# A change to a kernel

A Trainium2 kernel in raw Bass. Each change is traced through the code before it is run; then its result is given, and at the end why.

## The inputs

From the reference program:

~~~python
kernel_name = 'mk_flamingo_gated_d1_seqx_r2_6b4097'
~~~

The reference program's inputs, by name, type and shape:

~~~text
x: float32 [16, 224, 512]
ctx_768: float32 [16, 750, 384]
mask_BxS2_bk0: bool [16, 750]
g_xattn: float32 [1]
g_ffn: float32 [1]
L0_xattn_W_q: float32 [512, 512]
L0_xattn_W_k: float32 [384, 512]
L0_xattn_W_v: float32 [384, 512]
L0_xattn_W_o: float32 [512, 512]
L0_xattn_b_o: float32 [512]
L0_ffn_w1: float32 [2048, 512]
L0_ffn_b1: float32 [2048]
L0_ffn_w2: float32 [512, 2048]
L0_ffn_b2: float32 [512]
~~~

## The kernel

This version passes the check below. Parts that the changes do not touch are left out, as marked.

~~~python
from contextlib import ExitStack
import concourse.bass as bass
from concourse import mybir
from concourse.alu_op_type import AluOpType as ALU
ACT = mybir.ActivationFunctionType
AX = mybir.AxisListType
F32 = mybir.dt.float32
F16 = mybir.dt.float16
BF16 = mybir.dt.bfloat16
U8 = mybir.dt.uint8
NB = 16
TQ = 224
HT = TQ // 2
D = 512
KD = D // 128
J = 750
CH = J // 2
NT = 6
KT = J // NT
CD = 384
KC = CD // 128
H = 8
DH = 64
NP = H // 2
NU = 2 * H
F = 2048
KF = F // 128
NF = F // 512
PROBS = 4
WCH = 1024
NW = D * F // 128 // WCH
STAGES = 3
WS = 64.0
QSCALE = -(DH ** -0.5) / WS
BIG = 1e30
MAGIC = 12582912.0
QMAX = 127.0
EPS = 1e-5
CLIP = 1e-5
STAGE = {}
for _k in ("LC", "LX", "N1", "XN"):
    STAGE[_k] = 2
for _k in ("LM", "CX", "XT", "Q", "QL", "V", "K", "KL", "MB"):
    STAGE[_k] = 1
for _k in ("S", "E", "R", "T", "PV", "PL", "LR", "XB"):
    STAGE[_k] = 0
for _k in ("O", "L2", "L3", "L4", "XQ", "F1", "GE", "GS", "GM", "G2", "GI", "G3", "HT", "F2"):
    STAGE[_k] = -1
STAGE["PW"] = "projection weights"
STAGE["WA"] = "weight sums"
STAGE["WG"] = STAGE["WM"] = STAGE["WQ"] = "weight rounding"
STAGE_OF_ITEM = {("S", 0): 1, ("S", 1): 1, ("E", 0): 1, ("E", 1): 1, ("R", 0): 1, ("PV", NP - 1): -1,
                 ("PL", NP - 1): -1}
def stage(kind, n):
    return STAGE_OF_ITEM.get((kind, n), STAGE[kind])
SLOTS = [
    [("S", 2), ("R", 1), ("PV", 3), ("T", 0), ("LM", 0), ("PL", 3), ("XT", 0), ("E", 2), ("XT", 1), ("CX", 0),
     ("CX", 1)],
    [("S", 3), ("R", 2), ("T", 1), ("CX", 2), ("O", 0), ("Q", 0), ("LX", 0), ("PW", 0), ("E", 3), ("QL", 0),
     ("L2", 0)],
    [("S", 4), ("R", 3), ("T", 2), ("O", 1), ("LC", 0), ("L3", 0), ("E", 4), ("K", 0), ("L4", 0), ("KL", 0),
     ("PW", 1)],
    [("S", 5), ("R", 4), ("T", 3), ("K", 1), ("V", 0), ("E", 5), ("KL", 1), ("L2", 1)],
    [("S", 6), ("R", 5), ("XQ", 0), ("PV", 0), ("T", 4), ("F1", 0), ("E", 6), ("PL", 0), ("F1", 1), ("L3", 1),
     ("LR", 0)],
    [("S", 7), ("R", 6), ("T", 5), ("F1", 2), ("F1", 3), ("E", 7), ("GE", 0), ("L4", 1), ("V", 1), ("N1", 0)],
    [("S", 8), ("R", 7), ("T", 6), ("K", 2), ("XQ", 1), ("E", 8), ("KL", 2), ("GM", 0), ("Q", 1), ("QL", 1),
     ("XN", 0), ("PW", 2), ("PW", 3)],
    [("S", 9), ("R", 8), ("T", 7), ("V", 2), ("GS", 0), ("E", 9), ("K", 3), ("KL", 3), ("G2", 0)],
    [("S", 10), ("R", 9), ("PV", 1), ("T", 8), ("GI", 0), ("V", 3), ("E", 10), ("PL", 1)],
    [("S", 11), ("R", 10), ("T", 9), ("G3", 0), ("K", 4), ("F1", 4), ("E", 11), ("KL", 4), ("F1", 5),
     ("XB", 0)],
    [("S", 12), ("R", 11), ("T", 10), ("HT", 0), ("HT", 1), ("F1", 6), ("F1", 7), ("E", 12), ("GE", 1),
     ("V", 4), ("XB", 1)],
    [("S", 13), ("R", 12), ("T", 11), ("V", 5), ("GM", 1), ("E", 13), ("Q", 2), ("QL", 2)],
    [("S", 14), ("R", 13), ("PV", 2), ("T", 12), ("GS", 1), ("K", 5), ("E", 14), ("KL", 5), ("PL", 2),
     ("G2", 1)],
    [("S", 15), ("R", 14), ("T", 13), ("MB", 0), ("GI", 1), ("F2", 0), ("E", 15)],
    [("S", 0), ("R", 15), ("T", 14), ("G3", 1), ("K", 6), ("E", 0), ("Q", 3), ("KL", 6), ("QL", 3)],
    [("S", 1), ("R", 0), ("T", 15), ("HT", 2), ("HT", 3), ("K", 7), ("KL", 7), ("E", 1), ("F2", 1)],
]
ITEMS = []
for _n, _slot in enumerate(SLOTS):
    ITEMS += _slot + [("WA", _n)]
    ITEMS += [("WG", 0)] if _n == 0 else [("WM", 0)] if _n == 1 else [("WQ", _n - 2)] if _n < 14 else \
        [("WQ", 2 * _n - 16), ("WQ", 2 * _n - 15)]
TAIL = [
    ("PV", 3), ("PL", 3), ("O", 0), ("L2", 0), ("O", 1), ("L3", 0), ("L4", 0), ("XQ", 0), ("F1", 0), ("F1", 1),
    ("F1", 2), ("F1", 3), ("GE", 0), ("L2", 1), ("L3", 1), ("L4", 1), ("GM", 0), ("GS", 0), ("XQ", 1),
    ("F1", 4), ("F1", 5), ("G2", 0), ("GI", 0), ("F1", 6), ("F1", 7), ("GE", 1), ("G3", 0), ("HT", 0),
    ("HT", 1), ("GM", 1), ("GS", 1), ("G2", 1), ("GI", 1), ("G3", 1), ("F2", 0), ("HT", 2), ("HT", 3),
    ("F2", 1),
]
GROUPS = [item for item in ITEMS if item[0] in ("O", "XT", "V", "XQ", "F1", "PV", "Q", "K", "HT", "F2")]
RING = 4
BANK = {item: n % RING for n, item in enumerate(GROUPS)}
PER_BATCH = {
    "scores": NU, "turned": 2 * NU, "weighted": NP, "k_proj": 2 * NP, "v_proj": NT, "x_turned": 2,
    "q_proj": NP, "o_proj": 2, "xq_turned": 2, "hidden": 2 * NF, "h_turned": 4, "ffn_out": 2,
    "row_min": NU, "recips": NU, "pt_even": NU, "k_lo": 2 * NP, "q_lo": NP, "xt_lo": 2, "attn_lo": NP,
    "x_stats": 2, "x_mean": 2, "x_norm": 2, "x2": 2, "x2_stats": 2, "x2_mean": 2, "x2_cent": 2, "x2_max": 2,
    "x2_amp": 2, "x2_scale": 2, "x2_rec": 2, "x2_mult": 2, "x2_int": 2, "xq": 2, "xq_t": 2, "h_lin": 2 * NF,
# ... lines 103 to 107 left out
}
def last_user(group, items, before):
    for g in reversed(items[:items.index(group)]):
        if BANK.get(g) == BANK[group]:
            return g, 0
    for g in reversed(before):
        if BANK.get(g) == BANK[group]:
            return g, -1
    return None, 0
READ_BY = {
    "O": lambda n: ("x2", n), "XT": lambda n: ("xt_lo", n), "V": lambda n: ("v_out", n),
    "XQ": lambda n: ("xq_t", n), "F1": lambda n: ("h_lin", n), "PV": lambda n: ("attn_lo", n),
    "Q": lambda n: ("q_lo", n), "K": lambda n: ("k_lo", n),
    "HT": lambda n: (("ht_even", "ht_odd")[n % 2], n // 2), "F2": lambda n: ("y", n),
}
FULL = (2, 1, 0, -1)
def items_of(i):
    once = {-2: "projection weights", -1: "weight sums", 0: "weight rounding"}
    return TAIL if i == NB else [item for item in ITEMS if stage(*item) == once.get(i) or
                                 stage(*item) in FULL and 0 <= i + stage(*item) < NB]
STEADY = [item for item in ITEMS if stage(*item) in FULL]
LOOP_FROM, LOOP_TO = 2, NB - 2
def build(nc, x_d, ctx_d, mask_d, gx_d, gf_d, wq_d, wk_d, wv_d, wo_d, bo_d, w1_d, b1_d, w2_d, b2_d, out_d):
    with ExitStack() as stack:
        def sb(name, shape, dt):
            return stack.enter_context(nc.sbuf_tensor(name, shape, dt))
        def psum(name, shape, dt):
            return stack.enter_context(nc.psum_tensor(name, shape, dt))
        def sem(name):
            return stack.enter_context(nc.semaphore("s_" + name))
# ... lines 138 to 142 left out
        ones = sb("ones", [128, 128], F32)
        half_neg = sb("half_neg", [128, 2], F32)
        wq = sb("wq", [128, 2, KD, D], F16)
        wk = sb("wk", [128, 2, KC, D], F16)
        wv = sb("wv", [128, 2, KC, D], F16)
        wo = sb("wo", [128, 2, KD, D], F16)
        w1 = sb("w1", [128, KD * F], BF16)
        w2 = sb("w2", [128, KF * D], BF16)
        w1v = w1[:, :].rearrange("p (k f) -> p k f", k=KD)
        w2v = w2[:, :].rearrange("p (k n) -> p k n", k=KF)
        b1 = sb("b1", [HT, F], F32)
        gbo = sb("gbo", [HT, D], F32)
        gb2 = sb("gb2", [HT, D], F32)
        gate = sb("gate", [HT, 2], F32)
        tgate = sb("tgate", [HT, 2], F32)
        gx_ws = sb("gx_ws", [HT, 1], F32)
# ... lines 159 to 161 left out
        wthr = sb("wthr", [128, 4], F32)
# ... lines 163 to 192 left out
        h_sb = sb("h_sb", [128, F], F32)
        hq = sb("hq", [128, F], BF16)
        hqt = sb("hqt", [128, KF, HT], BF16)
# ... lines 196 to 199 left out
        tail_xqt = xt[:, :, :, :].rearrange("p a k q -> p (a k q)").bitcast(BF16)[:, 0:KD * HT]\
            .rearrange("p (k q) -> p k q", q=HT)
        def ffn_buffers(i, half):
            if i_is(i, NB) and half == 1:
                return tail_h, tail_hq, tail_hqt, tail_xqt
            return h_sb, hq, hqt, xqt
        s = {name: sem(name) for name in PER_BATCH}
        d_ctx, d_mask, d_x = sem("d_ctx"), sem("d_mask"), sem("d_x")
        d_k = [sem(f"d_k{n}") for n in range(NP)]
        d_q = [sem(f"d_q{n}") for n in range(NP)]
        d_res = [sem(f"d_res{n}") for n in range(2)]
        d_out = [sem(f"d_out{n}") for n in range(2)]
        d_w = [sem(f"d_w{n}") for n in range(4)]
        d_bias = sem("d_bias")
        d_chunk = [sem(f"d_chunk{n}") for n in range(STAGES)]
        passed = sem("passed")
        consts = sem("consts")
        zeroed = sem("zeroed")
        whi = sem("whi")
        wready = sem("wready")
        gates = sem("gates")
        gscale = sem("gscale")
        gbias = sem("gbias")
        w_abs = sem("w_abs")
        w_sum = sem("w_sum")
        w_total = sem("w_total")
        w_mean = sem("w_mean")
        w_thr = sem("w_thr")
        w_neg = sem("w_neg")
        w_quant = sem("w_quant")
        def count(name, b, n):
            return b * PER_BATCH[name] + (n + 1)
        def need(eng, name, b, n):
            value = count(name, b, n)
            if not isinstance(value, int) or value > 0:
                eng.wait_ge(s[name], value)
        def need_dma(eng, sm, times, b, parity=None):
            value = (b + 1) * (16 * times) if parity is None else (b - parity) * (8 * times) + 16 * times
            if not isinstance(value, int) or value > 0:
                eng.wait_ge(sm, value)
        def settle(eng):
            eng.sem_inc(passed, 1)
        def need_bank(pe, item, i, items, before):
            last, back = last_user(item, items, before)
            if last is not None:
                name, n = READ_BY[last[0]](last[1])
                need(pe, name, i + back + stage(*last), n)
        def bodies(eng, emit):
            for i in range(-2, LOOP_FROM):
                emit(i, i % 2, items_of(i), items_of(i - 1))
            with eng.Fori(LOOP_FROM // 2, LOOP_TO // 2) as twice:
                emit(twice * 2, 0, STEADY, STEADY)
                emit(twice * 2 + 1, 1, STEADY, STEADY)
            for i in range(LOOP_TO, NB + 1):
                emit(i, i % 2, items_of(i), items_of(i - 1))
        stage_q = h_sb[:, :].rearrange("p (k n) -> p k n", k=KD)
        stage_k = xr[:, :, :, :].rearrange("p a b n -> p (a b) n")[:, 0:KC, :]
        stage_v = v_sb[:, 1, 0:KC, :]
        stage_o = pt[:, :, :, :].rearrange("p a t q -> p (a t q)")[:, 0:KD * D].rearrange("p (k n) -> p k n", k=KD)
        SPLITS = [(wq, stage_q, wq_d), (wk, stage_k, wk_d), (wv, stage_v, wv_d), (wo, stage_o, wo_d)]
        USES_W = {"Q": 1, "K": 2, "V": 3, "O": 4}
        def chunk_stage(n):
            if n % STAGES < 2:
                return h_sb[:, (n % STAGES) * WCH:(n % STAGES + 1) * WCH]
            return xr[:, 1, :, :].rearrange("p a n -> p (a n)")
        def chunk_of(w_1, w_2, n):
            return (w_1, w_2)[n // NW][:, (n % NW) * WCH:(n % NW + 1) * WCH]
        block = stack.enter_context(nc.Block())
        @block.sync
        def _(sp):
            def emit(i, par, items, before):
                for kind, n in items:
                    if kind == "PW":
                        _, staged, dram = SPLITS[n]
                        sp.dma_start(staged, dram[:, :, :]).then_inc(d_w[n], 16)
                        continue
                    if kind in ("WA", "WQ"):
                        first = 0 if n == 0 and kind == "WA" else n + STAGES - 1
                        for m in range(first, n + STAGES):
                            if kind == "WA" and m == 0:
                                sp.wait_ge(wready, 2)
                            if kind == "WA" and m >= 2 * NW:
                                sp.wait_ge(w_abs, m - STAGES + 1)
                                sp.dma_start(chunk_stage(m), chunk_of(w1_d, w2_d, m - 2 * NW))\
                                    .then_inc(d_chunk[m % STAGES], 16)
                            elif kind == "WA":
                                if m >= STAGES:
                                    sp.wait_ge(w_abs, m - STAGES + 1)
                                sp.dma_start(chunk_stage(m), chunk_of(w1_d, w2_d, m))\
                                    .then_inc(d_chunk[m % STAGES], 16)
                            elif m < 2 * NW:
                                if m == STAGES - 1:
                                    sp.wait_ge(w_abs, 2 * NW)
                                else:
                                    sp.wait_ge(w_quant, m - STAGES + 1)
                                sp.dma_start(chunk_stage(m + 2 * NW), chunk_of(w1_d, w2_d, m))\
                                    .then_inc(d_chunk[(m + 2 * NW) % STAGES], 16)
                        continue
                    if kind in ("WM", "WG"):
                        continue
                    b = i + stage(kind, n)
                    p = (par + stage(kind, n)) % 2
                    if kind == "LC":
                        need(sp, "ctx_lo", b - 1, KC - 1)
                        settle(sp)
# ... lines 305 to 309 left out
                    elif kind == "LM":
                        need(sp, "mask_bias", b - 1, 0)
                        settle(sp)
                        sp.dma_start(mask[:, :], mask_d[b, :].partition_broadcast(HT)).then_inc(d_mask, 16)
                    elif kind == "LR":
                        if i_is(i, 1):
                            sp.wait_ge(w_quant, 2 * NW)
                        need_dma(sp, d_out[p], 2, b - 2, p)
                        settle(sp)
# ... lines 319 to 328 left out
                    elif kind == "KL" and n % 2 == 1:
# ... lines 330 to 334 left out
                        for e in range(2):
                            for part in range(2):
                                sp.dma_start(k_st[part * DH:(part + 1) * DH, 2 * j + e, :],
                                             k_nat[e * DH:(e + 1) * DH, part, :]).then_inc(d_k[j], 16)
                    elif kind == "F2":
                        need(sp, "y", b, n)
                        settle(sp)
                        sp.dma_start(out_d[b, :, n, :], xr[0:HT, p, n, :]).then_inc(d_out[p], 16)
                if i_is(i, -2):
                    sp.dma_start(gate[:, 0:1], gx_d[:].partition_broadcast(HT)).then_inc(d_bias, 16)
                    sp.dma_start(gate[:, 1:2], gf_d[:].partition_broadcast(HT)).then_inc(d_bias, 16)
                    sp.dma_start(gbo[:, :], bo_d[:].partition_broadcast(HT)).then_inc(d_bias, 16)
                    sp.dma_start(gb2[:, :], b2_d[:].partition_broadcast(HT)).then_inc(d_bias, 16)
                    sp.dma_start(b1[:, :], b1_d[:].partition_broadcast(HT)).then_inc(d_bias, 16)
            bodies(sp, emit)
            for p in range(2):
                sp.wait_ge(d_out[p], 32 * (NB // 2))
        @block.tensor
        def _(pe):
            pe.wait_ge(consts, 6)
            def split_product(out, terms, tiles):
                steps = [(t, a, c) for t in range(tiles) for a, c in ((0, 0), (1, 0), (0, 1))]
                for m, (t, a, c) in enumerate(steps):
                    lhs, rhs = terms(a, c, t)
                    mm = nc.tensor.matmul(out, lhs, rhs, start=(m == 0), stop=(m == len(steps) - 1))
                return mm
            def emit(i, par, items, before):
                for kind, n in items:
                    if kind == "WM":
                        pe.wait_ge(w_sum, 1)
                        need(pe, "pt_even", 0, 1)
                        nc.tensor.matmul(ps_t[:, 0, 0:2], ones[:, :], wsum[:, :], start=True,
                                         stop=True).then_inc(w_total, 1)
                        continue
                    if kind in ("PW", "WA", "WG", "WQ"):
                        continue
                    b = i + stage(kind, n)
                    p = (par + stage(kind, n)) % 2
                    g = ps_g[BANK[kind, n]] if (kind, n) in BANK else None
                    if n == 0 and kind in USES_W and i_is(b, 0):
                        pe.wait_ge(wready, USES_W[kind])
                    if g is not None:
                        need_bank(pe, (kind, n), i, items, before)
# ... lines 378 to 386 left out
                                                      q_st[:, h, part, half * HT:(half + 1) * HT],
                                                      k_st[:, h, c * CH:(c + 1) * CH],
                                                      start=(part == 0), stop=(part == 1))
                        mm.then_inc(s["scores"], 1)
                    elif kind == "T":
                        need(pe, "probs", b, n)
                        if n == 2 and i_is(i, 0):
                            pe.wait_ge(w_mean, 1)
                        for c in range(2):
                            need(pe, ("pt_even", "pt_odd")[c], b, n - 1)
                            for t in range(NT // 2):
                                key = (c * (NT // 2) + t) * KT
                                mm = nc.tensor.transpose(ps_t[0:KT, c, t * HT:(t + 1) * HT],
# ... lines 400 to 418 left out
                    elif kind == "Q":
                        need(pe, "xt_lo", b, 1)
                        split_product(g[:, 0:TQ], lambda a, c, k: (wq[:, a, k, n * 128:(n + 1) * 128],
                                                                   xt[:, c, k, :]), KD).then_inc(s["q_proj"], 1)
                    elif kind == "K":
                        need(pe, "ctx_lo", b, KC - 1)
# ... lines 425 to 443 left out
                    elif kind == "F1":
# ... lines 445 to 447 left out
                        if n == 0 and i_is(i, 1):
                            pe.wait_ge(w_quant, 2 * NW)
                        for k in range(KD):
                            mm = nc.tensor.matmul(g[0:HT, :], xqt_h[:, k, :], w1v[:, k, f * 512:(f + 1) * 512],
# ... lines 452 to 473 left out
        def _(dve):
            dve.memset(half_neg[:, :], -0.5).then_inc(consts, 1)
            def emit(i, par, items, before):
                for kind, n in items:
                    if kind == "PW":
                        w, staged, _ = SPLITS[n]
                        dve.wait_ge(whi, n + 1)
                        nc.vector.scalar_tensor_tensor(out=w[:, 1, :, :], in0=staged, scalar=WS, in1=w[:, 0, :, :],
                                                       op0=ALU.mult, op1=ALU.subtract).then_inc(wready, 1)
                        continue
                    if kind == "WG":
# ... lines 485 to 492 left out
                    if kind == "WM":
                        dve.wait_ge(w_abs, 2 * NW)
                        nc.vector.tensor_reduce(wsum[:, :], wabs[:, :].rearrange("p (a c) -> p a c", a=2), AX.X,
                                                ALU.add).then_inc(w_sum, 1)
# ... lines 497 to 499 left out
                        dve.wait_ge(w_mean, 1)
                        nc.vector.tensor_scalar(wthr[:, 0:2], wmean[:, :], 0.5, None, ALU.mult).then_inc(w_thr, 1)
                        nc.vector.tensor_scalar(wthr[:, 2:4], wmean[:, :], -0.5, None, ALU.mult).then_inc(w_thr, 1)
                        nc.vector.tensor_tensor(gw2[:, :], wmean[0:HT, 1:2], tgate[:, 1:2], ALU.mult)\
                            .then_inc(w_thr, 1)
                        continue
                    if kind == "WQ":
                        m = n // NW
                        at = n + 2 * NW
                        dve.wait_ge(d_chunk[at % STAGES], 16 * (at // STAGES + 1))
                        dve.wait_ge(w_thr, 3)
                        if n >= 2:
                            dve.wait_ge(w_quant, n - 1)
                        below = hq[:, (n % 2) * WCH:(n % 2 + 1) * WCH]
                        nc.vector.tensor_scalar(below, chunk_stage(at), wthr[:, 2 + m:3 + m], None,
                                                ALU.is_lt).then_inc(w_neg, 1)
                        dve.wait_ge(w_neg, n + 1)
                        nc.vector.scalar_tensor_tensor(out=chunk_of(w1, w2, n), in0=chunk_stage(at),
                                                       scalar=wthr[:, m:m + 1], in1=below, op0=ALU.is_gt,
                                                       op1=ALU.subtract).then_inc(w_quant, 1)
                        continue
                    if kind == "WA":
                        continue
                    b = i + stage(kind, n)
                    p = (par + stage(kind, n)) % 2
                    g = ps_g[BANK[kind[0] + {"QL": "", "KL": "", "PL": "V"}[kind], n]] \
                        if kind in ("QL", "KL", "PL") else ps_g[BANK[kind, n]] if (kind, n) in BANK else None
                    if kind == "S":
                        need(dve, "scores", b, n)
# ... lines 529 to 538 left out
                    elif kind == "T":
# ... lines 540 to 542 left out
                        nc.vector.tensor_copy(pt[0:KT, h % 2, 0:NT // 2, half * HT:(half + 1) * HT],
                                              ps_t[0:KT, 0, 0:NT // 2 * HT].rearrange("p (t q) -> p t q", q=HT))\
                            .then_inc(s["pt_even"], 1)
                    elif kind == "PL":
                        need(dve, "attn_hi", b, n)
                        nc.vector.tensor_tensor(attn[:, 1, n, :], g[:, 0:TQ], attn[:, 0, n, :], ALU.subtract)\
                            .then_inc(s["attn_lo"], 1)
                    elif kind == "KL":
                        need(dve, "k_hi", b, n)
                        c = n % 2
                        nc.vector.scalar_tensor_tensor(out=k_nat[:, 1, c * CH:(c + 1) * CH], in0=g[:, 0:CH],
                                                       scalar=1.0 / WS, in1=k_nat[:, 0, c * CH:(c + 1) * CH],
                                                       op0=ALU.mult, op1=ALU.subtract).then_inc(s["k_lo"], 1)
                    elif kind == "QL":
                        need(dve, "q_hi", b, n)
# ... lines 558 to 590 left out
                    elif kind == "L2":
# ... lines 592 to 601 left out
                        nc.vector.tensor_reduce(sm2[:, n, 2:3], xc[:, n, :], AX.X, ALU.max,
                                                apply_absolute_value=True).then_inc(s["x2_max"], 1)
                    elif kind == "L3":
                        need(dve, "x2_rstd", b, n)
# ... lines 606 to 609 left out
                        nc.vector.tensor_scalar(sm2[:, n, 4:5], sm2[:, n, 3:4], 1.0 / QMAX, wmean[0:HT, 0:1],
                                                ALU.mult, ALU.mult).then_inc(s["x2_scale"], 1)
                        nc.vector.reciprocal(sm2[:, n, 5:6], sm2[:, n, 3:4]).then_inc(s["x2_rec"], 1)
                        need(dve, "x2_rec", b, n)
                        nc.vector.tensor_scalar(sm2[:, n, 6:7], sm2[:, n, 5:6], sm2[:, n, 1:2], QMAX, ALU.mult,
                                                ALU.mult).then_inc(s["x2_mult"], 1)
                    elif kind == "L4":
                        need(dve, "x2_mult", b, n)
# ... lines 618 to 629 left out
                    elif kind == "F1":
# ... lines 631 to 636 left out
                        nc.vector.scalar_tensor_tensor(out=h_h[0:HT, f * 512:(f + 1) * 512], in0=g[0:HT, :],
                                                       scalar=sm2[:, half, 4:5], in1=b1[:, f * 512:(f + 1) * 512],
                                                       op0=ALU.mult, op1=ALU.add).then_inc(s["h_lin"], 1)
                    elif kind == "GM":
                        need(dve, "gelu", b, n)
                        h_h, _, _, _ = ffn_buffers(i, n)
                        nc.vector.tensor_reduce(smh[:, n, 2:3], h_h[0:HT, :], AX.X, ALU.max,
                                                apply_absolute_value=True).then_inc(s["h_max"], 1)
                    elif kind == "G2":
                        need(dve, "h_rms", b, n)
# ... lines 647 to 650 left out
                        nc.vector.tensor_scalar(smh[:, n, 4:5], smh[:, n, 3:4], 1.0 / QMAX, gw2[:, 0:1],
                                                ALU.mult, ALU.mult).then_inc(s["h_scale"], 1)
                        nc.vector.reciprocal(smh[:, n, 5:6], smh[:, n, 3:4]).then_inc(s["h_rec"], 1)
                        need(dve, "h_rec", b, n)
                        nc.vector.tensor_scalar(smh[:, n, 6:7], smh[:, n, 5:6], smh[:, n, 1:2], QMAX, ALU.mult,
                                                ALU.mult).then_inc(s["h_mult"], 1)
                    elif kind == "G3":
                        need(dve, "h_int", b, n)
                        need(dve, "h_sq", b, n)
                        h_h, hq_h, _, _ = ffn_buffers(i, n)
                        nc.vector.tensor_scalar(hq_h[0:HT, :], h_h[0:HT, :], MAGIC, None, ALU.subtract)\
                            .then_inc(s["hq"], 1)
                    elif kind == "HT" and n % 2 == 0:
                        need(dve, "h_turned", b, n)
# ... lines 665 to 678 left out
        def _(act):
            def emit(i, par, items, before):
                for kind, n in items:
                    if kind == "PW":
                        w, staged, _ = SPLITS[n]
                        act.wait_ge(d_w[n], 16)
                        nc.scalar.activation(w[:, 0, :, :], staged, ACT.Copy, scale=WS).then_inc(whi, 1)
                        continue
                    if kind == "WG":
                        act.wait_ge(d_bias, 80)
                        nc.scalar.activation(tgate[:, :], gate[:, :], ACT.Tanh).then_inc(gates, 1)
                        continue
                    if kind == "WA":
                        act.wait_ge(d_chunk[n % STAGES], 16 * (n // STAGES + 1))
                        if n >= 2:
                            act.wait_ge(w_abs, n - 1)
                        nc.scalar.activation(hq[:, (n % 2) * WCH:(n % 2 + 1) * WCH], chunk_stage(n), ACT.Abs,
                                             accum_out=wabs[:, n:n + 1]).then_inc(w_abs, 1)
                        continue
                    if kind in ("WQ", "WM"):
                        continue
                    b = i + stage(kind, n)
                    p = (par + stage(kind, n)) % 2
                    g = ps_g[BANK[kind, n]] if (kind, n) in BANK else None
                    if kind == "E":
                        need(act, "row_min", b, n)
# ... lines 705 to 772 left out
        def _(pool):
            nc.gpsimd.memset(ones[:, :], 1.0).then_inc(consts, 1)
            for m in (ident, ident_h):
                nc.gpsimd.memset(m[:, :], 0.0).then_inc(consts, 1)
            pool.wait_ge(consts, 4)
            for m in (ident, ident_h):
                nc.gpsimd.affine_select(out=m[:, :], in_=m[:, :], compare_op=ALU.not_equal, fill=1.0, base=0,
                                        pattern=[[-1, 128]], channel_multiplier=1).then_inc(consts, 1)
            def emit(i, par, items, before):
                for kind, n in items:
                    if kind in ("PW", "WA", "WG", "WM", "WQ"):
                        continue
                    b = i + stage(kind, n)
                    p = (par + stage(kind, n)) % 2
                    if kind == "R":
                        need(pool, "recips", b, n)
                        settle(pool)
                        nc.gpsimd.tensor_scalar(prob[:, n % PROBS, :], prob[:, n % PROBS, :], rrec[:, n:n + 1], 1.0,
                                                ALU.mult, ALU.mult).then_inc(s["probs"], 1)
                    elif kind == "CX":
                        need(pool, "ctx_hi", b, n)
# ... lines 794 to 810 left out
                    elif kind == "XB":
                        if n == 0:
                            need_dma(pool, d_res[p], 1, b, p)
                            if i_is(i, 0):
                                pool.wait_ge(gbias, 2)
                        nc.gpsimd.tensor_tensor(xr[0:HT, p, n, :], xr[0:HT, p, n, :], gbo[:, :], ALU.add)\
                            .then_inc(s["x_res"], 1)
# ... lines 818 to 843 left out
            bodies(pool, emit)
def i_is(i, value):
    return isinstance(i, int) and i == value
def kernel(**inputs):
    import numpy as np
    import concourse.bacc as bacc
    from concourse.bass_utils import run_bass_kernel_spmd
    def rows(w, tiles):
        w = np.asarray(w)
        return np.ascontiguousarray(w.reshape(tiles, 128, w.shape[1]).transpose(1, 0, 2))
# ... lines 854 to 872 left out
    args = [nc.dram_tensor(f"in_{k}", a.shape, mybir.dt.from_np(a.dtype), kind="ExternalInput").ap()
            for k, a in arrays.items()]
    out = nc.dram_tensor("out", (NB, HT, 2, D), F32, kind="ExternalOutput").ap()
# ... lines 876 to 880 left out
~~~

## The check

Each version is built for the chip and then run in the instruction-level simulator with its race detector on. The run must end, and the outputs must be finite and agree with the reference within bounds. A version can fail by a data race, a semaphore race, a deadlock, NaN or inf, wrong values, a read of memory that it has not written, or a refusal by the build. The simulator fills memory that was never written with NaN and refuses most reads of bytes that still belong to an earlier tile.

## Change 1, to the kernel above

~~~diff
--- before.py
+++ after.py
@@ -46,9 +46,6 @@
     STAGE[_k] = 0
 for _k in ("O", "L2", "L3", "L4", "XQ", "F1", "GE", "GS", "GM", "G2", "GI", "G3", "HT", "F2"):
     STAGE[_k] = -1
-STAGE["PW"] = "projection weights"
-STAGE["WA"] = "weight sums"
-STAGE["WG"] = STAGE["WM"] = STAGE["WQ"] = "weight rounding"
 STAGE_OF_ITEM = {("S", 0): 1, ("S", 1): 1, ("E", 0): 1, ("E", 1): 1, ("R", 0): 1, ("PV", NP - 1): -1,
                  ("PL", NP - 1): -1}
 def stage(kind, n):
@@ -56,16 +53,14 @@
 SLOTS = [
     [("S", 2), ("R", 1), ("PV", 3), ("T", 0), ("LM", 0), ("PL", 3), ("XT", 0), ("E", 2), ("XT", 1), ("CX", 0),
      ("CX", 1)],
-    [("S", 3), ("R", 2), ("T", 1), ("CX", 2), ("O", 0), ("Q", 0), ("LX", 0), ("PW", 0), ("E", 3), ("QL", 0),
-     ("L2", 0)],
-    [("S", 4), ("R", 3), ("T", 2), ("O", 1), ("LC", 0), ("L3", 0), ("E", 4), ("K", 0), ("L4", 0), ("KL", 0),
-     ("PW", 1)],
+    [("S", 3), ("R", 2), ("T", 1), ("CX", 2), ("O", 0), ("Q", 0), ("LX", 0), ("E", 3), ("QL", 0), ("L2", 0)],
+    [("S", 4), ("R", 3), ("T", 2), ("O", 1), ("LC", 0), ("L3", 0), ("E", 4), ("K", 0), ("L4", 0), ("KL", 0)],
     [("S", 5), ("R", 4), ("T", 3), ("K", 1), ("V", 0), ("E", 5), ("KL", 1), ("L2", 1)],
     [("S", 6), ("R", 5), ("XQ", 0), ("PV", 0), ("T", 4), ("F1", 0), ("E", 6), ("PL", 0), ("F1", 1), ("L3", 1),
      ("LR", 0)],
     [("S", 7), ("R", 6), ("T", 5), ("F1", 2), ("F1", 3), ("E", 7), ("GE", 0), ("L4", 1), ("V", 1), ("N1", 0)],
-    [("S", 8), ("R", 7), ("T", 6), ("K", 2), ("XQ", 1), ("E", 8), ("KL", 2), ("GM", 0), ("Q", 1), ("QL", 1),
-     ("XN", 0), ("PW", 2), ("PW", 3)],
+    [("S", 8), ("R", 7), ("T", 6), ("K", 2), ("XQ", 1), ("XN", 0), ("E", 8), ("KL", 2), ("GM", 0), ("Q", 1),
+     ("QL", 1)],
     [("S", 9), ("R", 8), ("T", 7), ("V", 2), ("GS", 0), ("E", 9), ("K", 3), ("KL", 3), ("G2", 0)],
     [("S", 10), ("R", 9), ("PV", 1), ("T", 8), ("GI", 0), ("V", 3), ("E", 10), ("PL", 1)],
     [("S", 11), ("R", 10), ("T", 9), ("G3", 0), ("K", 4), ("F1", 4), ("E", 11), ("KL", 4), ("F1", 5),
@@ -79,11 +74,17 @@
     [("S", 0), ("R", 15), ("T", 14), ("G3", 1), ("K", 6), ("E", 0), ("Q", 3), ("KL", 6), ("QL", 3)],
     [("S", 1), ("R", 0), ("T", 15), ("HT", 2), ("HT", 3), ("K", 7), ("KL", 7), ("E", 1), ("F2", 1)],
 ]
-ITEMS = []
-for _n, _slot in enumerate(SLOTS):
-    ITEMS += _slot + [("WA", _n)]
-    ITEMS += [("WG", 0)] if _n == 0 else [("WM", 0)] if _n == 1 else [("WQ", _n - 2)] if _n < 14 else \
-        [("WQ", 2 * _n - 16), ("WQ", 2 * _n - 15)]
+ONCE = {
+    -2: {1: [("PD", 0)], 2: [("PD", 1)], 3: [("PD", 2)], 6: [("PW", 0), ("PW", 1)]},
+    -1: {0: [("PD", 3)], 2: [("PW", 2)], 5: [("PW", 3)], 10: [("BD", 0)]},
+    0: {3: [("WM", 0)], 6: [("WG", 0)]},
+}
+for _n in range(2 * NW):
+    ONCE[-1 if _n < 13 else 0].setdefault((_n + 3) % 16, []).insert(0, ("WA", _n))
+    ONCE[0].setdefault(4 + _n * 3 // 4, []).append(("WQ", _n))
+def in_order(wanted, once):
+    return [item for n, slot in enumerate(SLOTS) for item in [x for x in slot if wanted(x)] + once.get(n, [])]
+STEADY = in_order(lambda item: True, {})
 TAIL = [
     ("PV", 3), ("PL", 3), ("O", 0), ("L2", 0), ("O", 1), ("L3", 0), ("L4", 0), ("XQ", 0), ("F1", 0), ("F1", 1),
     ("F1", 2), ("F1", 3), ("GE", 0), ("L2", 1), ("L3", 1), ("L4", 1), ("GM", 0), ("GS", 0), ("XQ", 1),
@@ -91,7 +92,7 @@
     ("HT", 1), ("GM", 1), ("GS", 1), ("G2", 1), ("GI", 1), ("G3", 1), ("F2", 0), ("HT", 2), ("HT", 3),
     ("F2", 1),
 ]
-GROUPS = [item for item in ITEMS if item[0] in ("O", "XT", "V", "XQ", "F1", "PV", "Q", "K", "HT", "F2")]
+GROUPS = [item for item in STEADY if item[0] in ("O", "XT", "V", "XQ", "F1", "PV", "Q", "K", "HT", "F2")]
 RING = 4
 BANK = {item: n % RING for n, item in enumerate(GROUPS)}
 PER_BATCH = {
@@ -120,12 +121,8 @@
     "Q": lambda n: ("q_lo", n), "K": lambda n: ("k_lo", n),
     "HT": lambda n: (("ht_even", "ht_odd")[n % 2], n // 2), "F2": lambda n: ("y", n),
 }
-FULL = (2, 1, 0, -1)
 def items_of(i):
-    once = {-2: "projection weights", -1: "weight sums", 0: "weight rounding"}
-    return TAIL if i == NB else [item for item in ITEMS if stage(*item) == once.get(i) or
-                                 stage(*item) in FULL and 0 <= i + stage(*item) < NB]
-STEADY = [item for item in ITEMS if stage(*item) in FULL]
+    return TAIL if i == NB else in_order(lambda item: 0 <= i + stage(*item) < NB, ONCE.get(i, {}))
 LOOP_FROM, LOOP_TO = 2, NB - 2
 def build(nc, x_d, ctx_d, mask_d, gx_d, gf_d, wq_d, wk_d, wv_d, wo_d, bo_d, w1_d, b1_d, w2_d, b2_d, out_d):
     with ExitStack() as stack:
@@ -146,10 +143,11 @@
         wk = sb("wk", [128, 2, KC, D], F16)
         wv = sb("wv", [128, 2, KC, D], F16)
         wo = sb("wo", [128, 2, KD, D], F16)
-        w1 = sb("w1", [128, KD * F], BF16)
-        w2 = sb("w2", [128, KF * D], BF16)
-        w1v = w1[:, :].rearrange("p (k f) -> p k f", k=KD)
-        w2v = w2[:, :].rearrange("p (k n) -> p k n", k=KF)
+        w12 = sb("w12", [128, KD * F + KF * D], BF16)
+        w1, w2 = w12[:, 0:KD * F], w12[:, KD * F:KD * F + KF * D]
+        w1_full = w12[:, :].bitcast(F32)
+        w1v = w1.rearrange("p (k f) -> p k f", k=KD)
+        w2v = w2.rearrange("p (k n) -> p k n", k=KF)
         b1 = sb("b1", [HT, F], F32)
         gbo = sb("gbo", [HT, D], F32)
         gb2 = sb("gb2", [HT, D], F32)
@@ -211,6 +209,7 @@
         d_out = [sem(f"d_out{n}") for n in range(2)]
         d_w = [sem(f"d_w{n}") for n in range(4)]
         d_bias = sem("d_bias")
+        d_full = [sem(f"d_full{n}") for n in range(NW)]
         d_chunk = [sem(f"d_chunk{n}") for n in range(STAGES)]
         passed = sem("passed")
         consts = sem("consts")
@@ -226,6 +225,7 @@
         w_mean = sem("w_mean")
         w_thr = sem("w_thr")
         w_neg = sem("w_neg")
+        w_first = sem("w_first")
         w_quant = sem("w_quant")
         def count(name, b, n):
             return b * PER_BATCH[name] + (n + 1)
@@ -258,44 +258,55 @@
         stage_o = pt[:, :, :, :].rearrange("p a t q -> p (a t q)")[:, 0:KD * D].rearrange("p (k n) -> p k n", k=KD)
         SPLITS = [(wq, stage_q, wq_d), (wk, stage_k, wk_d), (wv, stage_v, wv_d), (wo, stage_o, wo_d)]
         USES_W = {"Q": 1, "K": 2, "V": 3, "O": 4}
-        def chunk_stage(n):
-            if n % STAGES < 2:
-                return h_sb[:, (n % STAGES) * WCH:(n % STAGES + 1) * WCH]
+        def ring(m):
+            if m % STAGES < 2:
+                return h_sb[:, (m % STAGES) * WCH:(m % STAGES + 1) * WCH]
             return xr[:, 1, :, :].rearrange("p a n -> p (a n)")
-        def chunk_of(w_1, w_2, n):
-            return (w_1, w_2)[n // NW][:, (n % NW) * WCH:(n % NW + 1) * WCH]
+        def columns(w, n):
+            return w[:, (n % NW) * WCH:(n % NW + 1) * WCH]
+        def float_chunk(eng, n, again):
+            if n < NW:
+                if eng is not None:
+                    eng.wait_ge(d_full[n], 16)
+                return columns(w1_full, n)
+            m = n - NW + NW * again
+            if eng is not None:
+                eng.wait_ge(d_chunk[m % STAGES], 16 * (m // STAGES + 1))
+            return ring(m)
         block = stack.enter_context(nc.Block())
         @block.sync
         def _(sp):
             def emit(i, par, items, before):
                 for kind, n in items:
-                    if kind == "PW":
+                    if kind == "PD":
                         _, staged, dram = SPLITS[n]
                         sp.dma_start(staged, dram[:, :, :]).then_inc(d_w[n], 16)
                         continue
+                    if kind == "BD":
+                        sp.dma_start(gate[:, 0:1], gx_d[:].partition_broadcast(HT)).then_inc(d_bias, 16)
+                        sp.dma_start(gate[:, 1:2], gf_d[:].partition_broadcast(HT)).then_inc(d_bias, 16)
+                        sp.dma_start(gbo[:, :], bo_d[:].partition_broadcast(HT)).then_inc(d_bias, 16)
+                        sp.dma_start(gb2[:, :], b2_d[:].partition_broadcast(HT)).then_inc(d_bias, 16)
+                        sp.dma_start(b1[:, :], b1_d[:].partition_broadcast(HT)).then_inc(d_bias, 16)
+                        continue
                     if kind in ("WA", "WQ"):
-                        first = 0 if n == 0 and kind == "WA" else n + STAGES - 1
-                        for m in range(first, n + STAGES):
-                            if kind == "WA" and m == 0:
+                        load = n + 2 if kind == "WA" else NW + n + 2
+                        if kind == "WQ" and not 0 <= n < 2 * NW - 2:
+                            continue
+                        for m in range(0 if kind == "WA" and n == 0 else load, load + 1):
+                            if m < NW:
+                                sp.dma_start(columns(w1_full, m), columns(w1_d, m)).then_inc(d_full[m], 16)
+                                continue
+                            at = m - NW
+                            if at < STAGES:
                                 sp.wait_ge(wready, 2)
-                            if kind == "WA" and m >= 2 * NW:
+                            elif at - STAGES < NW:
                                 sp.wait_ge(w_abs, m - STAGES + 1)
-                                sp.dma_start(chunk_stage(m), chunk_of(w1_d, w2_d, m - 2 * NW))\
-                                    .then_inc(d_chunk[m % STAGES], 16)
-                            elif kind == "WA":
-                                if m >= STAGES:
-                                    sp.wait_ge(w_abs, m - STAGES + 1)
-                                sp.dma_start(chunk_stage(m), chunk_of(w1_d, w2_d, m))\
-                                    .then_inc(d_chunk[m % STAGES], 16)
-                            elif m < 2 * NW:
-                                if m == STAGES - 1:
-                                    sp.wait_ge(w_abs, 2 * NW)
-                                else:
-                                    sp.wait_ge(w_quant, m - STAGES + 1)
-                                sp.dma_start(chunk_stage(m + 2 * NW), chunk_of(w1_d, w2_d, m))\
-                                    .then_inc(d_chunk[(m + 2 * NW) % STAGES], 16)
-                        continue
-                    if kind in ("WM", "WG"):
+                            else:
+                                sp.wait_ge(w_quant, at - STAGES + 1)
+                            sp.dma_start(ring(at), columns(w2_d, at)).then_inc(d_chunk[at % STAGES], 16)
+                        continue
+                    if kind in ("PW", "WM", "WG"):
                         continue
                     b = i + stage(kind, n)
                     p = (par + stage(kind, n)) % 2
@@ -340,12 +351,6 @@
                         need(sp, "y", b, n)
                         settle(sp)
                         sp.dma_start(out_d[b, :, n, :], xr[0:HT, p, n, :]).then_inc(d_out[p], 16)
-                if i_is(i, -2):
-                    sp.dma_start(gate[:, 0:1], gx_d[:].partition_broadcast(HT)).then_inc(d_bias, 16)
-                    sp.dma_start(gate[:, 1:2], gf_d[:].partition_broadcast(HT)).then_inc(d_bias, 16)
-                    sp.dma_start(gbo[:, :], bo_d[:].partition_broadcast(HT)).then_inc(d_bias, 16)
-                    sp.dma_start(gb2[:, :], b2_d[:].partition_broadcast(HT)).then_inc(d_bias, 16)
-                    sp.dma_start(b1[:, :], b1_d[:].partition_broadcast(HT)).then_inc(d_bias, 16)
             bodies(sp, emit)
             for p in range(2):
                 sp.wait_ge(d_out[p], 32 * (NB // 2))
@@ -362,11 +367,11 @@
                 for kind, n in items:
                     if kind == "WM":
                         pe.wait_ge(w_sum, 1)
-                        need(pe, "pt_even", 0, 1)
+                        need(pe, "pt_even", 0, 3)
                         nc.tensor.matmul(ps_t[:, 0, 0:2], ones[:, :], wsum[:, :], start=True,
                                          stop=True).then_inc(w_total, 1)
                         continue
-                    if kind in ("PW", "WA", "WG", "WQ"):
+                    if kind in ("PD", "BD", "PW", "WA", "WG", "WQ"):
                         continue
                     b = i + stage(kind, n)
                     p = (par + stage(kind, n)) % 2
@@ -390,7 +395,7 @@
                         mm.then_inc(s["scores"], 1)
                     elif kind == "T":
                         need(pe, "probs", b, n)
-                        if n == 2 and i_is(i, 0):
+                        if n == 4 and i_is(i, 0):
                             pe.wait_ge(w_mean, 1)
                         for c in range(2):
                             need(pe, ("pt_even", "pt_odd")[c], b, n - 1)
@@ -505,20 +510,21 @@
                         continue
                     if kind == "WQ":
                         m = n // NW
-                        at = n + 2 * NW
-                        dve.wait_ge(d_chunk[at % STAGES], 16 * (at // STAGES + 1))
-                        dve.wait_ge(w_thr, 3)
-                        if n >= 2:
-                            dve.wait_ge(w_quant, n - 1)
                         below = hq[:, (n % 2) * WCH:(n % 2 + 1) * WCH]
-                        nc.vector.tensor_scalar(below, chunk_stage(at), wthr[:, 2 + m:3 + m], None,
-                                                ALU.is_lt).then_inc(w_neg, 1)
+                        place = hqt[:, :, :].rearrange("p k q -> p (k q)")[:, 0:WCH] if n == 0 \
+                            else columns((w1, w2)[m], n)
                         dve.wait_ge(w_neg, n + 1)
-                        nc.vector.scalar_tensor_tensor(out=chunk_of(w1, w2, n), in0=chunk_stage(at),
-                                                       scalar=wthr[:, m:m + 1], in1=below, op0=ALU.is_gt,
-                                                       op1=ALU.subtract).then_inc(w_quant, 1)
-                        continue
-                    if kind == "WA":
+                        rounded = nc.vector.scalar_tensor_tensor(out=place, in0=float_chunk(dve, n, True),
+                                                                 scalar=wthr[:, m:m + 1], in1=below,
+                                                                 op0=ALU.is_gt, op1=ALU.subtract)
+                        if n == 0:
+                            rounded.then_inc(w_first, 1)
+                            dve.wait_ge(w_first, 1)
+                            nc.vector.tensor_copy(columns(w1, 0), place).then_inc(w_quant, 1)
+                        else:
+                            rounded.then_inc(w_quant, 1)
+                        continue
+                    if kind in ("PD", "BD", "WA"):
                         continue
                     b = i + stage(kind, n)
                     p = (par + stage(kind, n)) % 2
@@ -689,13 +695,13 @@
                         nc.scalar.activation(tgate[:, :], gate[:, :], ACT.Tanh).then_inc(gates, 1)
                         continue
                     if kind == "WA":
-                        act.wait_ge(d_chunk[n % STAGES], 16 * (n // STAGES + 1))
+                        chunk = float_chunk(act, n, False)
                         if n >= 2:
                             act.wait_ge(w_abs, n - 1)
-                        nc.scalar.activation(hq[:, (n % 2) * WCH:(n % 2 + 1) * WCH], chunk_stage(n), ACT.Abs,
+                        nc.scalar.activation(hq[:, (n % 2) * WCH:(n % 2 + 1) * WCH], chunk, ACT.Abs,
                                              accum_out=wabs[:, n:n + 1]).then_inc(w_abs, 1)
                         continue
-                    if kind in ("WQ", "WM"):
+                    if kind in ("PD", "BD", "WQ", "WM"):
                         continue
                     b = i + stage(kind, n)
                     p = (par + stage(kind, n)) % 2
@@ -780,7 +786,18 @@
                                         pattern=[[-1, 128]], channel_multiplier=1).then_inc(consts, 1)
             def emit(i, par, items, before):
                 for kind, n in items:
-                    if kind in ("PW", "WA", "WG", "WM", "WQ"):
+                    if kind == "WQ":
+                        chunk = float_chunk(pool, n, True)
+                        pool.wait_ge(w_thr, 3)
+                        pool.wait_ge(w_abs, 2 * NW)
+                        if n >= 2:
+                            pool.wait_ge(w_quant, n - 1)
+                        m = n // NW
+                        nc.gpsimd.tensor_scalar(hq[:, (n % 2) * WCH:(n % 2 + 1) * WCH], chunk,
+                                                wthr[:, 2 + m:3 + m], 1.0, ALU.is_lt, ALU.mult)\
+                            .then_inc(w_neg, 1)
+                        continue
+                    if kind in ("PD", "BD", "PW", "WA", "WG", "WM"):
                         continue
                     b = i + stage(kind, n)
                     p = (par + stage(kind, n)) % 2
~~~

### Trace

1. Diff in order.
 - Stage table: PW, WA, WG, WM and WQ leave `STAGE`, and PW leaves `SLOTS`. XN moves from the end of slot 6 to just after XQ 1.
 - `ONCE`, `in_order`: one-time items are placed by iteration and slot. PD (projection DMA) and BD (bias DMA) are new kinds. `GROUPS` now comes from `STEADY`.
 - `w12` holds both bf16 weights, and `w1_full` views it as fp32.
 - New semaphores `d_full[8]` and `w_first`.
 - `ring`, `columns` and `float_chunk` replace `chunk_stage` and `chunk_of`.
 - SP: PD, BD, and new load indices for WA and WQ.
 - PE: WM waits for pt_even 3, and T 4 waits for `w_mean`.
 - DVE: WQ loses its compare, and n=0 goes through `hqt`.
 - ACT: WA reads through `float_chunk`.
 - Pool: the compare of WQ into `hq`.

2. Sizes. NW = 512*2048/128/1024 = 8. `w12` has 16384 bf16 = 32768 B per partition, which is 8192 fp32, exactly w1 in float. Float chunk n is bytes 4096n to 4096n+4096. Rounded chunk n is bytes 2048n to 2048n+2048, for w1 (n<8) and w2 (n≥8) alike. Space does not grow, since two tensors became one.

3. Does rounding in place destroy floats still needed? n=0 writes over its own chunk 0, so it goes to `hqt` (16*112 = 1792 elements, 1024 used) and is copied after `dve.wait_ge(w_first, 1)`. n=1 writes 2048..4096, in chunk 0, which that wait has released. n=3 writes in chunk 1: Pool's n=3 waited for w_quant 2 (rounding 1 complete) before w_neg 4, which DVE awaits. n=2 also writes in chunk 1, last read by rounding 1, while Pool n=2 waited only for w_quant 1. DVE program order stands between the two, with slot 5's S 7 and T 5 in between. Whether a wait there covers rounding 1 lies in lines left out. For n=8, bytes 16384 on are float chunk 4, last used at n=4: clear.

4. `hq` halves: Pool waits `w_abs` 16, so ACT is done writing, and `w_quant` n-1, so DVE has read slot n%2. DVE waits `w_neg` n+1. G3 and HT have b=-1 at i=0 and are filtered out. The buffer is safe. The Pool inputs are fp32 in SBUF, a [P,1] pointer scalar and 1.0, the shape R already uses.

5. Projection weights: PW 0 and 1 at i=-2 slot 6 follow PD 0 and 1 (slots 1 and 2). PW 2 at i=-1 slot 2 precedes V 0 in slot 3, which waits for wready 3. PW 3 at slot 5 precedes S 0 of batch 0 in DVE order, hence also the first writes of `pt`. The order of `wready` stays 1, 2, 3, 4.

6. SP loads for WA. `load = n + 2`: WA 0 issues m=0,1,2, and WA n then issues m=n+2. For m<8 the target is `w1_full`. WA 6 issues m=8 (at=0, waits wready 2, so h_sb and xr staging are free). WA 9 issues m=11, at=3, waiting for w_abs 9, that is, WA 8, the reader of at=0. WA 14 issues m=16, at=8, into ring 2 (`8 % 3`), waiting for w_abs 14. WA 15 issues m=17, at=9, ring 0. So WA leaves at=8 and at=9 loaded for the second pass: `float_chunk(…, 8, True)` has m=8 and waits `d_chunk[2]` at 48, the third load of ring 2 (at=2,5,8). That agrees.

7. SP loads for WQ. `load = NW + n + 2`, skipped only outside `0 <= n < 2 * NW - 2`. Is anything loaded twice? WQ 0 gives m=10, at=2; WQ 1 gives at=3; WQ 7 gives at=9. All of at=2..9 were already issued by WA 8..15. Continuing from at=9 would need WQ 8 (m=18, at=10) to be the first. So WQ 0..7 reload eight ring entries.

8. First trip of that: WQ 0 in slot 4 of i=0. `at < STAGES`, so `sp.wait_ge(wready, 2)`, long met, then a DMA into `ring(2)` = xr[:,1]. The previous DMA into ring 2 is at=8 from WA 14 in slot 1. Does SP wait for it? No SP line waits on `d_chunk`. Slot 3's KL 1 waits on `k_lo`, which concerns K. LR 0 has `need_dma(d_out, 2, -2, 0)`, value -32+32 = 0, so no wait. Hence two writes of the same bytes, columns 2 and 0 of w2, are unordered. The Trainium skill's DMA page says that two DMAs on one queue are not ordered in their writes; only the full completion semaphore orders them.

9. Next trips: WQ 1, at=3, ring 0, waits w_abs 9, already met; it writes over at=9 of WA 15, again with no wait on d_chunk[0]. WQ 3, at=5, ring 2, waits w_abs 11, met: it may overlap WQ 0's load. WQ 6, at=8, ring 2, waits w_abs 14. Now the reader: Pool WQ 8 waits `d_chunk[2]` at 48, met by WA's three loads while the loads of WQ 0, 3 and 6 (up to 96) may still be writing xr[:,1]. DMA write against Pool and DVE reads is unordered too. WQ 9, WQ 10 and later face the same early counts, so the data could also be wrong.

10. The one-time order of WM and WG: `0: {3: [("WM", 0)], 6: [("WG", 0)]}`. DVE's WM computes `gw2` from `tgate[:, 1:2]`, while ACT writes `tgate` in WG, slot 6. Formerly WG was in slot 0, ahead of WM. Does a wait close it? The printed waits in WM are w_abs and w_mean; three lines before the second are left out. ACT reaches slot 6 only after E 6, which needs row_min 6, presumably from S 6, behind WM on DVE. Without an unseen wait, `tgate` is read before it is written (NaN); with a wait on `gates` there, DVE and ACT would block each other. This is a second fault either way.

11. Which is met first? SP reaches WQ 0 after KL 1's `k_lo`, produced on DVE ahead of WM in slot 3. WM then still needs w_abs 16, a PE matmul and the mean before `gw2`. The duplicate DMA is therefore normally issued sooner.

12. Weighing: the repeated ring loads of WQ 0 and WQ 1 are unordered on every schedule, since no line on SP awaits the loads at=8 and at=9 that they write over. The tgate read comes later and partly rests on unseen lines. The forecast is a data race on the ring buffers xr[:,1] and h_sb between second loads by WQ and the loads of WA, with the early `tgate` read as the next candidate.

Verdict before the run: it fails with a data race (chance of passing: 3 in 100).

### Result

The version read memory that it had not written, or went out of bounds.

~~~text
RuntimeError: Attempt to read data for sbuf tensor tgate (id: 19) accessed memory that's uninitialized
~~~

## Trying a fix

Step 10 found it: `tgate` is the tensor that the message names, read for `gw2` in WM, slot 3, before WG in slot 6. WG must precede WM again. The guard in steps 7 to 9 still repeats ring loads; it is mended too, since only WQ 8 to 13 have loads left.

~~~diff
--- before.py
+++ after.py
@@ -78,5 +78,5 @@
     -2: {1: [("PD", 0)], 2: [("PD", 1)], 3: [("PD", 2)], 6: [("PW", 0), ("PW", 1)]},
     -1: {0: [("PD", 3)], 2: [("PW", 2)], 5: [("PW", 3)], 10: [("BD", 0)]},
-    0: {3: [("WM", 0)], 6: [("WG", 0)]},
+    0: {3: [("WG", 0), ("WM", 0)]},
 }
 for _n in range(2 * NW):
@@ -292,5 +292,5 @@
                     if kind in ("WA", "WQ"):
                         load = n + 2 if kind == "WA" else NW + n + 2
-                        if kind == "WQ" and not 0 <= n < 2 * NW - 2:
+                        if kind == "WQ" and not NW <= n < 2 * NW - 2:
                             continue
                         for m in range(0 if kind == "WA" and n == 0 else load, load + 1):
~~~

With WG ahead of WM, Tanh and its likely wait on `gates` come before `gw2`, as in the passing kernel; BD is issued an iteration earlier. SP now loads each entry once: 0 to 9 by WA, 10 to 15 by WQ 8 to 13, behind `w_abs` 16 or the matching `w_quant`. The remaining risk is the overwrite of float chunk 1 by rounding 2, resting on DVE order alone, and hidden lines around the moved XN. A pass is more likely than not. Chance of passing: 77 in 100.

The patched version passed the check.

The pass confirms both edits together and neither alone; it was not run on a chip. WG before WM cures the read, by way of a wait on `gates` that must stand in DVE's left-out WG lines, since no printed DVE line has one. The guard stops the repeated loads, a race no run reported. The change keeps its in-place rounding and gives up only WG's later place; WG in slot 0, 1 or 2 would also stand before WM. "resting on DVE order alone" goes too far: a wait may stand in left-out lines of S 7 or T 5.

## Why change 1 failed

The rule comes from the code and the message: a producer must come before its reader on a path that something orders. In the original kernel WG stood in slot 0 and WM in slot 1, and likely a wait on `gates` in DVE's left-out WG lines protected the read. A chip would be harmed: `gw2` would be computed from stale SBUF bytes, and it scales every `h_scale`. Not run on a chip.

The trace in hindsight. Step 10 found the pair but left it as NaN or a deadlock. Step 11 then ranked it second: "The duplicate DMA is therefore normally issued sooner." SP's issue time was argued, but not what the checker reports when; the message shows that `tgate` came first.

The ring fault of steps 7 to 9 recounts correctly, but no run shows it. The patched version lacks it: `not NW <= n < 2 * NW - 2` makes WQ 8, at=10, the first load by WQ. Step 12's "on every schedule" is right only in that no printed wait orders these loads; it does not make that fault the first met. Its forecast of a data race as the failure, with the `tgate` read only the next candidate, was false, and so was the verdict's kind of failure.

To carry over. When one-time setup items move to new slots, list for each one the tensors it reads. Check that a wait which covers their writes still stands before the read on the reader's queue, and that the writer can get to its write without waiting for anything behind that wait. A wait held by one item may silently have covered the next.
